# A change to a kernel

A Trainium2 kernel in raw Bass. Each change is traced through the code before it is run; then its result is given, and at the end why.

## The inputs

From the reference program:

~~~python
kernel_name = 'mk_gnn_ffn_d1_gnn_r8_e2c68f'
~~~

The reference program's inputs, by name, type and shape:

~~~text
x: float32 [1250, 512]
src: int32 [21250]
dst: int32 [21250]
edge_attr_20: float32 [21250, 20]
edge_attr_3: float32 [21250, 3]
edge_weight: float32 [21250]
L0_gnn_W_in2f_s: float32 [128, 128]
L0_gnn_W_in2f_v: float32 [128, 128]
L0_gnn_Wf1: float32 [20, 128]
L0_gnn_bf1: float32 [128]
L0_gnn_Wf2: float32 [128, 768]
L0_gnn_bf2: float32 [768]
L0_gnn_W1_s: float32 [256, 128]
L0_gnn_W1_v: float32 [256, 128]
L0_gnn_W2_s: float32 [128, 128]
L0_gnn_W2_v: float32 [128, 128]
L0_ffn_w_gating: float32 [512, 16]
L0_ffn_w1: float32 [16, 512, 256]
L0_ffn_w2: float32 [16, 256, 512]
~~~

## The kernel

This version passes the check below. Parts that the changes do not touch are left out, as marked.

~~~python
import concourse.bass as bass
from concourse import mybir
from contextlib import ExitStack
import numpy as np
F32 = mybir.dt.float32
BF16 = mybir.dt.bfloat16
I32 = mybir.dt.int32
U32 = mybir.dt.uint32
ALU = mybir.AluOpType
ACT = mybir.ActivationFunctionType
AX = mybir.AxisListType
N = 1250
# ... lines 13 to 16 left out
P = 125
NC = N // P
# ... lines 19 to 39 left out
NE = 16
CW = C + NE
WITHIN = "the smaller of a count of thresholds and the last bucket"
CAP = min(N, N * 4 // NE)
# ... lines 44 to 47 left out
ETILES = (2 * N + NE * (TB - 1)) // TB
ESLOT = 4 * HID + 2 * D
ESLOTS = 14
EBASE = 3584 - ESLOT
EWITHIN = "a place in the ring of experts' weights, worked out from a count of at most 15"
LN2 = float(np.log(2.0))
EPS = 1e-5
Y0 = float(1.0 / np.sqrt(4.0 * np.pi))
Y1 = float(np.sqrt(3.0 / (4.0 * np.pi)))
# ... lines 57 to 69 left out
def build(nc, x_in, src_in, dst_in, ea_in, ev_in, ew_in, win_s, win_v, wf1_in, bf1_in, wf2_in, bf2_in,
          w1s_in, w1v_in, w2s_in, w2v_in, wg_in, we1_in, we2_in, out):
    ctx = ExitStack()
    with ctx:
        def sb(name, shape, dt=F32):
            return ctx.enter_context(nc.sbuf_tensor(name, shape, dt))
        def sem(name):
            return ctx.enter_context(nc.semaphore(name))
# ... lines 78 to 96 left out
        iota_f = sb("iota_f", [128, 256])
# ... lines 98 to 107 left out
        part_f = sb("part_f", [128, 1])
# ... lines 109 to 128 left out
        gate_w = front(C, [4, NE])
        w2T = front(C, [2, C])
        x = sb("x", [P, NC, D])
        stats = sb("stats", [P, NC, 6])
        ln_t = sb("ln_t", [P, 6, NC])
        rstd = sb("rstd", [P, NC])
        shift = sb("shift", [P, NC])
        xn = sb("xn", [P, 2, D])
        xT = sb("xT", [128, 2, 4 * P])
        tab_sb = front(P, [2, 4, CW])
        xw_parts = front(P, [NC, 4, NE])
        xw = sb("xw", [P, NC, NE])
        lg = sb("lg", [P, NC, NE])
        lg_v = sb("lg_v", [P, NE])
        assert NB * 4 * C == 5 * ESLOT
        agg = region.rearrange("p (b m) -> p b m", b=NB)
        o = 0
        ea = region[0:P, o:o + EC * NRBF].rearrange("p (k f) -> p k f", f=NRBF)
        o += EC * NRBF
        ind_flat = region[0:P, o:o + NB * EC]
        ind = ind_flat.rearrange("p (b k) -> p b k", b=NB)
        o += NB * EC
        incl_flat = region[0:P, o:o + NB * EC]
        incl = incl_flat.rearrange("p (b k) -> p b k", b=NB)
        assert o + NB * EC <= NB * 4 * C
        bin_reset = carve(work)(P, [NB, EC])
        ev = front(P, [EC, 3])
        ew = front(P, [EC])
        src_i = front(P, [EC], I32)
        dst_i = front(P, [EC], I32)
        srcf = front(P, [EC])
        bucketf = front(P, [EC])
        lane_f = front(P, [EC])
        lane_half = front(P, [EC])
        tile_f = front(P, [EC])
        cnt = sb("cnt", [P, 8, NB])
        cnt_i = sb("cnt_i", [P, NB], I32)
        early = carve(shared)
        rec_all = early(P, [EC, REC])
        nrm = early(P, [4, EC])
        sq = front(P, [EC, 3])
        slot_i = early(P, [3, EC], I32)
        lane_oh = early(P, [2, KS, 128], BF16)
        tile_oh = early(P, [2, KS, WIDE])
        idx_all = sb("idx_all", [128, SLOTCOLS], U32)
        idx_f = sb("idx_f", [128, 2 * WIDE])
        cum_b = sb("cum_b", [NB, 1])
        cum_le = sb("cum_le", [NB, SLOTCOLS])
        tile_bucket = sb("tile_bucket", [1, SLOTCOLS], I32)
        idx16 = sb("idx16", [128, 4, HALF], U32)
        no_edge = sb("no_edge", [1, REC])
        zero = sb("zero", [128, 4 * C])
        of_work = carve(work)
        rec = of_work(128, [4, HALF, REC])
        rec_u = rec.bitcast(U32)
        onehot = sb("onehot", [128, 8, COLS])
        lanes = sb("lanes", [128, 8, COLS])
        loop = carve(shared)
        xg = loop(128, [8, 4, C])
        fT = of_work(128, [128])
        sp_t = of_work(128, [3, 512])
        h = of_work(128, [2, 512])
        dot = of_work(128, [3, C])
        msg = loop(128, [4, 9, C])
        chunks = carve(shared)
        aT = chunks(C, [2, 8, P])
        sT = sb("sT", [C, 3, P])
        spT = sb("spT", [C, 2, P])
        vT = sb("vT", [C, 2, 3, P])
        tri_b = sb("tri_b", [P, P], BF16)
        ones_b = sb("ones_b", [P, P], BF16)
        tile_iota = sb("tile_iota", [P, ETILES])
        late = carve(part_of_big(EBASE + 11 * ESLOT, 3 * ESLOT))
        g = late(P, [10, NC, NE])
        gs = late(P, [16, NC])
        masks = late(P, [2, NC + 1, NE], BF16)
        elane_oh = late(P, [2, NC, 128])
# ... lines 206 to 218 stand in the diff
        spare_i = sb("spare_i", [128, ETILES], I32)
        sidx = sb("sidx", [128, ETILES], U32)
        landed = sb("landed", [1, ETILES - 1], I32)
        same = sb("same", [1, ETILES - 1])
        order = sb("order", [1, ETILES], I32)
        at_expert = sb("at_expert", [1, ETILES], I32)
        rows = carve(part_of_big(EBASE + 14 * ESLOT, ROWS - 3 * ESLOT))
        xd = rows(128, [XD, D])
        yo = rows(128, [2, D])
        xdT = rows(128, [2, D])
        hidden_rows = carve(part_of_big(0, EBASE))
        hs = hidden_rows(128, [2, HID])
        hT = hidden_rows(128, [2, 2, 128])
        ps = ctx.enter_context(nc.psum_tensor("ps", [128, 8, 512], F32))
        s_sp_tick = sem("s_sp_tick")
        s_pool_tick = sem("s_pool_tick")
        s_pool_step = sem("s_pool_step")
        s_xin = sem("s_xin")
        s_srcin = sem("s_srcin")
        s_evin = sem("s_evin")
        s_eain = sem("s_eain")
        s_win = sem("s_win")
        s_winf = sem("s_winf")
        s_pool_const = sem("s_pool_const")
        s_dve = sem("s_dve")
        s_stats = sem("s_stats")
        s_sqrt = sem("s_sqrt")
        s_norm = sem("s_norm")
        s_nrm2 = sem("s_nrm2")
        s_xn = sem("s_xn")
        s_xnT = sem("s_xnT")
        s_xT = sem("s_xT")
        s_tabmm = sem("s_tabmm")
        s_tabsb = sem("s_tabsb")
        s_tabst = [sem(f"s_tabst{b}") for b in range(2)]
        s_wprep = sem("s_wprep")
        s_recf = sem("s_recf")
        s_recv = sem("s_recv")
        s_rect = sem("s_rect")
        s_reset = sem("s_reset")
        s_zeros = sem("s_zeros")
        s_wf1in = sem("s_wf1in")
        s_rowtot = sem("s_rowtot")
        s_cntmm = sem("s_cntmm")
        s_slotoh = sem("s_slotoh")
        s_lane = sem("s_lane")
        s_bf2 = sem("s_bf2")
        s_bf2T = sem("s_bf2T")
        s_recw = sem("s_recw")
        s_steps = sem("s_steps")
        s_slots = sem("s_slots")
        s_laneoh = sem("s_laneoh")
        s_invmm = sem("s_invmm")
        s_idx = sem("s_idx")
        s_agg0 = sem("s_agg0")
        s_zero = sem("s_zero")
        s_slotv = sem("s_slotv")
        s_slotsum = sem("s_slotsum")
        s_tiles = sem("s_tiles")
        s_idx16 = sem("s_idx16")
        s_recin = [sem(f"s_recin{b}") for b in range(4)]
        s_xgfirst = [sem(f"s_xgfirst{b}") for b in range(2)]
        s_xgrest = [sem(f"s_xgrest{b}") for b in range(2)]
        s_onehot = sem("s_onehot")
        s_lanes = sem("s_lanes")
        s_recT = sem("s_recT")
        s_fT = sem("s_fT")
        s_hmm = sem("s_hmm")
        s_act = sem("s_act")
        s_sp = sem("s_sp")
        s_h = sem("s_h")
        s_w = sem("s_w")
        s_sc = sem("s_sc")
        s_dot = sem("s_dot")
        s_dot3 = sem("s_dot3")
        s_msgv = sem("s_msgv")
        s_msga = sem("s_msga")
        s_scat = sem("s_scat")
        s_acc = sem("s_acc")
        s_cum_b = sem("s_cum_b")
        s_cum_le = sem("s_cum_le")
        s_bucket = sem("s_bucket")
        s_aggT = sem("s_aggT")
        s_aTv = sem("s_aTv")
        s_aTa = sem("s_aTa")
        s_sv = sem("s_sv")
        s_sp1 = sem("s_sp1")
        s_spa = sem("s_spa")
        s_spT = sem("s_spT")
        s_vT = sem("s_vT")
        s_o = sem("s_o")
        s_x1 = sem("s_x1")
        s_yn = sem("s_yn")
        s_xwp = sem("s_xwp")
        s_xw = sem("s_xw")
        s_neg = sem("s_neg")
        s_gatemm = sem("s_gatemm")
        s_gatew = sem("s_gatew")
        s_wwmm = sem("s_wwmm")
        s_ww = sem("s_ww")
        s_lgv = sem("s_lgv")
        s_yst = [sem(f"s_yst{b}") for b in range(2)]
        s_gmax = sem("s_gmax")
        s_gexp = sem("s_gexp")
        s_masks = sem("s_masks")
        s_lateconst = sem("s_lateconst")
        s_sread = sem("s_sread")
# ... lines 326 to 331 stand in the diff
        s_xdT = sem("s_xdT")
        s_xdTsb = sem("s_xdTsb")
        s_hid = sem("s_hid")
        s_hT = sem("s_hT")
        s_eo = sem("s_eo")
        s_hs = sem("s_hs")
        s_hTsb = sem("s_hTsb")
        s_yo = sem("s_yo")
        s_added = [sem(f"s_added{b}") for b in range(2)]
        s_order = sem("s_order")
        s_stored = sem("s_stored")
        s_egate = sem("s_egate")
        s_sidx = sem("s_sidx")
        s_at = sem("s_at")
        block = ctx.enter_context(nc.Block())
        def halves(eng, step):
            for q in range(PEEL):
                step(q, q % 4, q // 4, q // 2)
            with eng.Fori(0, LOOPS) as i:
                for k in range(PEEL, PEEL + 4):
                    step(4 * i + k, k % 4, i + k // 4, 2 * i + k // 2)
            for q in range(HALVES - LAST, HALVES):
                step(q, q % 4, q // 4, q // 2)
        def is_last(q):
            return isinstance(q, int) and q == HALVES
        def beyond(q):
            return isinstance(q, int) and q > HALVES
        def twos(eng, count, step):
            for c in range(2):
                step(c, c, 0)
            with eng.Fori(1, count // 2) as i:
                for b in range(2):
                    step(2 * i + b, b, i)
        def ahead(eng, count, step):
            for c in range(2):
                step(c, c, 0, lambda k: True)
            with eng.Fori(1, count // 2 - 1) as i:
                for b in range(2):
                    step(2 * i + b, b, i, lambda k: True)
            for c in range(count - 2, count):
                step(c, c % 2, c // 2, lambda k, c=c: c + k < count)
        def last_part(b):
            return ps[0:P, 0, 320:320 + CW] if b else ps[0:P, 1, 0:CW]
        def each(count, step):
            for c in range(count):
                step(c, c % 2, c // 2, lambda k, c=c: c + k < count)
        def in_two(eng, to, of, done):
            for rows in (slice(0, SPLIT), slice(SPLIT, P)):
                eng.dma_start(to[rows], of[rows]).then_inc(done, 16)
        @block.sync
        def _(sp):
            in_two(sp, src_i, src_in.rearrange("(p k) -> p k", k=EC), s_srcin)
            in_two(sp, x[:], x_in.rearrange("(c p) d -> p c d", p=P), s_xin)
            in_two(sp, ev, ev_in.rearrange("(p k) i -> p k i", k=EC), s_evin)
            in_two(sp, ew, ew_in.rearrange("(p k) -> p k", k=EC), s_evin)
            in_two(sp, dst_i, dst_in.rearrange("(p k) -> p k", k=EC), s_evin)
            sp.dma_start(wf2_raw, wf2_in[:, 0:4 * C]).then_inc(s_win, 16)
            sp.dma_start(bf2_raw[:].rearrange("c (h o) -> c h o", o=2),
                         bf2_in[0:4 * C].rearrange("(h c o) -> c h o", h=2, o=2)).then_inc(s_win, 16)
            sp.dma_start(w1_raw[:, 0, :, :], w1s_in.rearrange("(f t) c -> f t c", t=2)).then_inc(s_win, 16)
            sp.dma_start(w1_raw[:, 1, :, :], w1v_in.rearrange("(f t) c -> f t c", t=2)).then_inc(s_win, 16)
            sp.dma_start(w2_raw[:, 0, :], w2s_in).then_inc(s_win, 16)
            sp.dma_start(w2_raw[:, 1, :], w2v_in).then_inc(s_win, 16)
            in_two(sp, ea, ea_in.rearrange("(p k) f -> p k f", k=EC), s_eain)
            def store_tab(c, b, n):
                wait_apart(sp, s_tabsb, c + 1, s_sp_tick)
                sp.dma_start(node_tab[bass.ds(P * c, SPLIT), :].rearrange("p (m d) -> p m d", m=4),
                             tab_sb[0:SPLIT, b, :, 0:C]).then_inc(s_tabst[b], 16)
                sp.dma_start(node_tab[bass.ds(P * c + SPLIT, P - SPLIT), :].rearrange("p (m d) -> p m d", m=4),
                             tab_sb[SPLIT:P, b, :, 0:C]).then_inc(s_tabst[b], 16)
            twos(sp, NC, store_tab)
            sp.wait_ge(s_recf, NC)
            sp.wait_ge(s_recw, 1)
            sp.wait_ge(s_recv, 1)
            for rows in (slice(0, SPLIT), slice(SPLIT, P)):
# ... lines 407 to 410 left out
            sp.dma_start(agg, zero[:].unsqueeze(1).broadcast_to([128, NB, 4 * C])).then_inc(s_agg0, 16)
# ... lines 412 to 457 left out
        def _(pool):
            pc = [0]
            def link(ins):
                pc[0] += 1
                ins.then_inc(s_pool_step, 1)
                pool.wait_ge(s_pool_step, pc[0])
            g_ = nc.gpsimd
            halves_of_edge = edge_w.bitcast(BF16).rearrange("p (k w) -> p k w", w=2)
            g_.iota(iota_f[:], pattern=[[1, 256]], base=0, channel_multiplier=0,
                    allow_small_or_imprecise_dtypes=True).then_inc(s_pool_const, 1)
            g_.iota(part_f[:], pattern=[[1, 1]], base=0, channel_multiplier=1,
# ... lines 469 to 490 left out
            g_.iota(spare_i[:], pattern=[[0, ETILES]], base=N + 1, channel_multiplier=1)
# ... lines 492 to 507 left out
            g_.tensor_copy(rec_all[:, :, R_DST].bitcast(I32), dst_i).then_inc(s_recw, 1)
# ... lines 509 to 525 left out
            g_.tensor_tensor(xw[:], xw_parts[:, :, 0, :], ln_t[:, 5, :].unsqueeze(2).broadcast_to([P, NC, NE]),
# ... lines 527 to 561 left out
            pool.wait_ge(s_eidx, 1)
            for b in range(2):
                pool.wait_ge(s_yst[b], 32 * (NC // 2))
            def gather_tokens(p):
                wait_if(pool, s_xdT, p - XD + 1)
                nc.gpsimd.indirect_dma_start(
                    xd[:, p % XD, :], None, y_tab,
                    bass.IndirectOffsetOnAxis(ap=eidx[:, p:p + 1], axis=0)).then_inc(s_xdin[p % XD], 16)
            def add_rows(p, b):
# ... lines 571 to 576 left out
                nc.gpsimd.indirect_dma_start(
                    out, bass.IndirectOffsetOnAxis(ap=sidx[:, p:p + 1], axis=0),
# ... lines 579 to 581 left out
            pool.wait_ge(s_sidx, 1)
# ... lines 583 to 589 left out
        def _(act):
            chain = [0]
            def link(ins):
                chain[0] += 1
                ins.then_inc(s_act, 1)
                act.wait_ge(s_act, chain[0])
# ... lines 596 to 598 left out
            act.dma_start(winx[:, 1:4, 0:C], win_v.unsqueeze(1).broadcast_to([C, 3, C])).then_inc(s_winf, 16)
# ... lines 600 to 608 left out
            both = 1.0 / np.sqrt(2.0 * C) / np.sqrt(float(C))
            for kind, odd, scale in ((0, 0, Y0), (0, 1, Y1 / np.sqrt(3.0)), (1, 0, Y1), (1, 1, Y0)):
                nc.scalar.mul(w1[:, kind, odd, :], w1_raw[:, kind, odd, :], float(scale * both))
            nc.scalar.mul(w2x[:, 0, 0:C], w2_raw[:, 0, :], float(1.0 / np.sqrt(float(C))))
            nc.scalar.mul(w2x[:, 1:4, 0:C], w2_raw[:, 1:2, :].broadcast_to([C, 3, C]), float(1.0 / np.sqrt(float(C))))
# ... lines 614 to 652 left out
            def lane_step(j, b):
                act.wait_ge(s_invmm, FULL + j - 1)
                for k in range(KS):
                    ins = nc.scalar.activation(lane_oh[:, b, k, :], iota_f[0:P, 0:128], ACT.Sign,
# ... lines 657 to 666 left out
            nc.scalar.copy(gate_w.rearrange("c m e -> c (m e)"), ps[:, 5, 0:4 * NE])
            nc.scalar.copy(w2T.rearrange("c k d -> c (k d)"), ps[:, 5, C:3 * C]).then_inc(s_gatew, 1)
            act.wait_ge(s_wwmm, 1)
            nc.scalar.copy(w2x[:, :, C:CW], ps[:, 5, 3 * C:3 * C + 4 * NE].rearrange("c (m e) -> c m e", m=4)).then_inc(s_ww, 1)
# ... lines 671 to 692 left out
            def weights_of(q, m4, n4):
# ... lines 694 to 697 left out
                for t in range(count):
                    ins = nc.scalar.activation(lanes[:, t, :], iota_f[:, 0:COLS], ACT.Abs, scale=-1.0,
# ... lines 700 to 752 left out
            nc.scalar.activation(tile_iota[:], iota_f[0:P, 0:ETILES], ACT.Copy, bias=1.0, scale=float(TB)).then_inc(s_lateconst, 1)
# ... lines 754 to 767 left out
            def scale(p, b):
                act.wait_ge(s_eo, p + 1)
                wait_if(act, s_added[b], 16 * (p // 2))
                nc.scalar.activation(yo[:, b, :], ps[:, 5 + b, :], ACT.Copy, scale=egate[:, p:p + 1]).then_inc(s_yo, 1)
            relu(0, 0)
            act.wait_ge(s_egate, 1)
# ... lines 774 to 778 left out
        def _(dve):
            chain = [0]
            def link(ins):
                chain[0] += 1
                ins.then_inc(s_dve, 1)
                dve.wait_ge(s_dve, chain[0])
# ... lines 785 to 807 left out
            link(v.tensor_tensor(ind, bucketf.unsqueeze(1).broadcast_to([P, NB, EC]),
                                 iota_f[0:P, 0:NB].unsqueeze(2).broadcast_to([P, NB, EC]), ALU.is_equal))
# ... lines 810 to 828 left out
            v.engine_nop().then_inc(s_tiles, 1)
# ... lines 830 to 835 left out
            link(v.tensor_scalar(cum_b[:], ps[0:NB, 0, 64:65], float(LAG), None, ALU.add))
            v.tensor_scalar(cum_le[:], iota_f[0:NB, 0:SLOTCOLS], cum_b[:, 0:1], None, ALU.is_ge).then_inc(s_cum_le, 1)
            link(v.scalar_tensor_tensor(slot_i[:, 0, :], bucketf, -float(P), srcf, ALU.mult, ALU.add))
# ... lines 839 to 848 left out
            def tile_step(s, b, n, lanes_from=KS_ACT):
                wait_if(dve, s_invmm, s - 1)
                for k in range(KS):
                    col = KS * s + k
                    if k >= lanes_from:
                        v.tensor_scalar(lane_oh[:, b, k, :], iota_f[0:P, 0:128], lane_f[:, bass.ds(col, 1)], None,
                                        ALU.is_equal)
                    ins = v.tensor_scalar(tile_oh[:, b, k, :], iota_f[0:P, 0:WIDE], tile_f[:, bass.ds(col, 1)],
# ... lines 857 to 865 left out
            v.tensor_tensor(rec_all[:, :, R_U:R_U + 3], ev, nrm[:, 2, :].unsqueeze(2).broadcast_to([P, EC, 3]),
# ... lines 867 to 873 left out
            v.scalar_tensor_tensor(idx_all[:, 0:WIDE], parts[:, 0, :], float(EC), idx_f[:, 0:WIDE],
                                   ALU.mult, ALU.add).then_inc(s_idx, 1)
            dve.wait_ge(s_bucket, 1)
            link(v.tensor_scalar(tile_bucket[:], ps[0:1, 0, 128:128 + SLOTCOLS], float(NB - 1), None, ALU.min))
# ... lines 878 to 888 left out
            def messages(q, m4, n4, n2, t):
# ... lines 890 to 898 left out
                v.tensor_tensor(m[:, 0:9:8, :], W[:, 0:2, :], xs[:, 0:1, :].broadcast_to([128, 2, C]),
# ... lines 900 to 903 left out
                v.tensor_tensor(m[:, 1:4, :], W[:, 3:4, :].broadcast_to([128, 3, C]), xs[:, 1:4, :], ALU.mult)
# ... lines 905 to 937 left out
                        accumulate(HALF * q + t - LAG, (t - LAG) % HALF, bucket[t])
            halves(dve, step)
            bucket = messages(HALVES, HALVES % 4, HALVES // 4, HALVES // 2, 0)
            for t in range(LAG + 1):
                accumulate(HALF * HALVES + t - LAG, (t - LAG) % HALF, bucket[t])
            def copy_aT(c, b):
                dve.wait_ge(s_aggT, c + 1)
                wait_if(dve, s_sv, c - 1)
                v.tensor_copy(aT[:, b, :, 0:BIG].rearrange("p (h m) n -> p h m n", h=2),
                              ps[:, (2 * c) % 3, :].rearrange("p (m h n) -> p h m n", m=4, h=2)[:, :, :, 0:BIG]).then_inc(s_aTv, 1)
            def copy_vT(c, b):
                dve.wait_ge(s_sv, c + 1)
                wait_if(dve, s_o, c - 1)
                v.tensor_copy(vT[:, b, :, :], ps[:, 4 + c % 3, P:4 * P].rearrange("p (i n) -> p i n", i=3)).then_inc(s_vT, 1)
            def softplus(c, b):
                dve.wait_ge(s_spa, c + 1)
                v.scalar_tensor_tensor(spT[:, b, :], sT[:, 2, :], -LN2, sT[:, 0, :], ALU.add, ALU.add).then_inc(s_spT, 1)
            def add_outputs(c):
                dve.wait_ge(s_o, c + 1)
                xc = x[:, c, :]
                of_v = ps[0:P, 4 + c % 3, 0:3 * CW].rearrange("p (i d) -> p i d", i=3)
                v.tensor_reduce(lg_v[:], of_v[:, :, C:CW].rearrange("p i e -> p e i"), AX.X, ALU.add).then_inc(s_lgv, 1)
                v.tensor_tensor(xc[:, 0:C], xc[:, 0:C], ps[0:P, 3, 0:C], ALU.add)
                dve.wait_ge(s_lgv, c + 1)
                v.tensor_tensor(lg[:, c, :], lg_v[:], ps[0:P, 3, C:CW], ALU.add)
                xv = xc[:, C:D].rearrange("p (d i) -> p i d", i=3)
                v.tensor_tensor(xv, xv, of_v[:, :, 0:C], ALU.add).then_inc(s_x1, 1)
                dve.wait_ge(s_x1, c + 1)
                v.bn_stats(stats[:, c, :], xc).then_inc(s_dve, 1)
            def chunk(c, b, n, more):
                if c:
                    add_outputs(c - 1)
                if more(2):
                    copy_aT(c + 2, b)
                if more(1):
                    copy_vT(c + 1, 1 - b)
                    softplus(c + 1, 1 - b)
            copy_aT(0, 0)
            copy_aT(1, 1)
            copy_vT(0, 0)
            softplus(0, 0)
            each(NC, chunk)
            add_outputs(NC - 1)
            chain[0] += NC
            dve.wait_ge(s_dve, chain[0])
            dve.wait_ge(s_xw, 1)
            norm_scales(1)
            def by_expert(a):
                return a.unsqueeze(2).broadcast_to([P, NC, NE])
            iota_e = iota_f[0:P, 0:NE].unsqueeze(1).broadcast_to([P, NC, NE])
            link(v.tensor_tensor(lg[:], lg[:], xw[:], ALU.add))
            link(v.tensor_reduce(gs[:, 0, :], lg[:], AX.X, ALU.max))
            link(v.tensor_tensor(g[:, 3, :, :], lg[:], by_expert(gs[:, 0, :]), ALU.subtract))
            dve.wait_ge(s_sqrt, 3)
            norm_finish(1)
            dve.wait_ge(s_norm, 2)
            v.tensor_tensor(g[:, 0, :, :], g[:, 3, :, :], by_expert(rstd[:]), ALU.mult).then_inc(s_gmax, 1)
            def first_of(a, same):
                link(v.scalar_tensor_tensor(g[:, 3, :, :], same, -float(NE), iota_e, ALU.mult, ALU.add))
                link(v.tensor_reduce(gs[:, 4 + a, :], g[:, 3, :, :], AX.X, ALU.min))
                link(v.tensor_tensor(masks[:, a, 0:NC, :], g[:, 3, :, :], by_expert(gs[:, 4 + a, :]), ALU.is_equal))
            link(v.memset(masks[:, :, NC, :], 0.0))
            link(v.tensor_tensor(g[:, 2, :, :], lg[:], by_expert(gs[:, 0, :]), ALU.is_equal))
            first_of(0, g[:, 2, :, :])
            dve.wait_ge(s_gexp, 1)
            link(v.scalar_tensor_tensor(g[:, 0, :, :], masks[:, 0, 0:NC, :], 0.0, g[:, 1, :, :], ALU.is_equal, ALU.mult))
            link(v.tensor_reduce(gs[:, 3, :], g[:, 0, :, :], AX.X, ALU.max))
            link(v.tensor_tensor(g[:, 2, :, :], g[:, 0, :, :], by_expert(gs[:, 3, :]), ALU.is_equal))
            first_of(1, g[:, 2, :, :])
            v.engine_nop().then_inc(s_masks, 1)
            link(v.tensor_reduce(gs[:, 0, :], g[:, 1, :, :], AX.X, ALU.add))
            link(v.reciprocal(gs[:, 2, :], gs[:, 0, :]))
            link(v.tensor_tensor(gs[:, 3, :], gs[:, 3, :], gs[:, 2, :], ALU.mult))
            link(v.tensor_tensor(gs[:, 6, :], gs[:, 2, :], gs[:, 3, :], ALU.add))
# ... lines 1012 to 1019 stand in the diff
            def by_choice(a):
                return a.broadcast_to([P, 2, NC, NE])
            link(v.tensor_scalar(kept[:, 1, :], cum[:, 0, NC, :], float(CAP), None, ALU.min))
            link(v.tensor_tensor(g[:, 4:6, :, :], cum[:, :, 0:NC, :], by_choice(kept.unsqueeze(2)), ALU.add))
            link(v.tensor_tensor(tiles_f[:, 0, :], cum[:, 1, NC, :], kept[:, 1, :], ALU.add))
            link(v.tensor_scalar(tiles_i[:, 0, :], tiles_f[:, 0, :], float(CAP), float(TB - 1), ALU.min, ALU.add))
            link(v.tensor_scalar(tiles_i[:, 1, :], tiles_i[:, 0, :], 7, None, ALU.arith_shift_right))
            link(v.tensor_scalar(tiles_f[:, 1, :], tiles_i[:, 1, :], 1.0, float(TB), ALU.max, ALU.mult))
            link(v.tensor_tensor_scan(tiles_f[:, 2, :], ones[0:P, 0:NE], tiles_f[:, 1, :], 1.0, ALU.mult, ALU.add))
            link(v.tensor_tensor(tiles_f[:, 0, :], tiles_f[:, 2, :], tiles_f[:, 1, :], ALU.subtract))
            link(v.scalar_tensor_tensor(g[:, 6:8, :, :], g[:, 4:6, :, :], float(CAP), masks[:, :, 0:NC, :], ALU.is_lt, ALU.mult))
            link(v.tensor_tensor(g[:, 8:10, :, :], g[:, 4:6, :, :],
                                 by_choice(tiles_f[:, 0, :].unsqueeze(1).unsqueeze(1)), ALU.add))
            link(v.tensor_tensor(g[:, 8:10, :, :], g[:, 8:10, :, :], g[:, 6:8, :, :], ALU.mult))
            link(v.tensor_reduce(gs[:, 8:10, :], g[:, 8:10, :, :], AX.X, ALU.add))
            link(v.scalar_tensor_tensor(gs[:, 9, :], gs[:, 3, :], 0.0, gs[:, 9, :], ALU.is_gt, ALU.mult))
            slot1, gate = gs[:, 8:10, :], gs[:, 2:4, :]
            link(v.tensor_scalar(place_i[:, 0, :, :], slot1, -1.0, None, ALU.add))
            link(v.tensor_scalar(place_i[:, 1, :, :], place_i[:, 0, :, :], 127, None, ALU.bitwise_and))
            link(v.tensor_scalar(place_i[:, 2, :, :], place_i[:, 0, :, :], 7, None, ALU.arith_shift_right))
            link(v.tensor_copy(place, place_i[:, 1:3, :, :]))
            dve.wait_ge(s_lateconst, 1)
            for a in range(2):
                link(v.tensor_tensor(elane_oh[:, a, :, :], iota_f[0:P, 0:128].unsqueeze(1).broadcast_to([P, NC, 128]),
# ... lines 1044 to 1054 stand in the diff
            link(v.tensor_reduce(before[:, 0, :], reached, AX.X, ALU.add))
            link(v.tensor_scalar(before[:, 1, :], before[:, 0, :], float(NE - 1), float(ESLOT), ALU.min, ALU.mult))
            link(v.tensor_scalar(before[:, 0, :], before[:, 1, :], float(ESLOT * (ESLOTS - 1)), -float(ESLOT * ESLOTS),
# ... lines 1058 to 1069 stand in the diff
                dve.wait_ge(s_xdT, p + 1)
                wait_if(dve, s_hid, p - 1)
                v.tensor_copy(xdT[:, p % 2, :], ps[:, p % 2, :]).then_inc(s_xdTsb, 1)
            def copy_hT(p):
                dve.wait_ge(s_hT, p + 1)
                wait_if(dve, s_eo, p - 1)
                b = p % 2
                v.tensor_copy(hT[:, b, :, :].rearrange("p a n -> p (a n)"), ps[:, 4, HID * b:HID * b + HID]).then_inc(s_hTsb, 1)
            copy_xd(0)
            copy_xd(1)
            copy_hT(0)
            for p in range(ETILES):
                if p + 2 < ETILES:
                    copy_xd(p + 2)
                if p + 1 < ETILES:
                    copy_hT(p + 1)
        @block.tensor
        def _(pe):
            mm = nc.tensor.matmul
            pe.wait_ge(s_pool_const, 12)
            pe.wait_ge(s_rowtot, 1)
            mm(ps[0:P, 0, 0:NB], tri[:], cnt[:, 0, :], start=True, stop=True)
            mm(ps[0:P, 0, 32:32 + NB], ones[0:P, 0:P], cnt[:, 0, :], start=True, stop=True).then_inc(s_cntmm, 1)
            pe.wait_ge(s_winf, 80)
            def transposes_of_xn(b, bank, signal):
                for m in range(4):
                    part = xn[:, b, 0:C] if m == 0 else xn[:, b, C + m - 1:D:3]
                    ins = nc.tensor.transpose(ps[:, bank, P * m:P * m + P], part, ident[0:P, 0:P])
                ins.then_inc(signal, 1)
            def xn_T(c, b):
                pe.wait_ge(s_xn, c + 1)
                wait_if(pe, s_xT, c - 1)
                transposes_of_xn(b, 6 + b, s_xnT)
            def invert(s, b, lanes_of_act=True):
                pe.wait_ge(s_slotoh, s + 1)
                if lanes_of_act:
                    pe.wait_ge(s_laneoh, s - FULL + 1)
                bank = 1 if lanes_of_act else 3
                for k in range(KS):
                    ins = mm(ps[:, bank, 0:2 * WIDE], lane_oh[:, b, k, :], tile_oh[:, b, k, :].bitcast(BF16),
                             start=isinstance(s, int) and s in (0, FULL) and k == 0,
                             stop=isinstance(s, int) and s == STEPS - 1 and k == KS - 1)
                ins.then_inc(s_invmm, 1)
            def project(c, b, n, more):
                if more(1):
                    xn_T(c + 1, 1 - b)
                pe.wait_ge(s_xT, c + 1)
                wait_if(pe, s_tabsb, c - 1)
                for m in range(4):
                    ins = mm(ps[0:P, 4 + b, CW * m:CW * m + CW] if m < 3 else last_part(b), xT[:, b, P * m:P * m + P],
                             winx[:, m, :], start=True, stop=True)
                ins.then_inc(s_tabmm, 1)
            def slots_of(first, last):
                for c in range(first, last):
                    pe.wait_ge(s_slotv, c + 1)
                    ins = mm(ps[0:P, 2, 0:EC], ident[0:P, 0:P], incl[:, c, :], start=c == 0, stop=c == NB - 1)
                if last == NB:
                    ins.then_inc(s_slotsum, 1)
            pe.wait_ge(s_tiles, 1)
            mm(ps[0:NB, 0, 64:65], cnt[:, 2, :], ident[0:P, 0:1], start=True, stop=True).then_inc(s_cum_b, 1)
            slots_of(0, NB)
            pe.wait_ge(s_cum_le, 1)
            mm(ps[0:1, 0, 128:128 + SLOTCOLS], ones[0:NB, 0:1], cum_le[:], start=True, stop=True).then_inc(s_bucket, 1)
            xn_T(0, 0)
            project(0, 0, 0, lambda k: True)
            for c in range(1, NC):
                project(c, c % 2, c // 2, lambda k, c=c: c + k < NC)
                invert(c - 1, (c - 1) % 2, False)
            invert(NC - 1, (NC - 1) % 2, False)
            pe.wait_ge(s_bf2, 1)
            nc.tensor.transpose(ps[0:12, 2, 256:384], bf2_parts[:].rearrange("c j g -> c (j g)"), ident[:]).then_inc(s_bf2T, 1)
            invert(FULL, 0)
            invert(FULL + 1, 1)
            with pe.Fori(FULL // 2 + 1, STEPS // 2 - 1) as i:
                for b in range(2):
# ... lines 1145 to 1148 left out
            mm(ps[:, 3, 0:2 * WIDE], step_diff[:], idx_f[:], start=False, stop=True).then_inc(s_slots, 1)
# ... lines 1150 to 1154 left out
            gate = ps[:, 5, 0:4 * NE].rearrange("c (m e) -> c m e", m=4)
            mm(gate, ident[:], winx[:, :, C:CW], start=True, stop=False)
            for m in range(4):
                ins = mm(gate, step_diff[:], winx[:, m:m + 1, C:CW].broadcast_to([C, 4, NE]), start=False, stop=m == 3)
            ins.then_inc(s_gatemm, 1)
            pe.wait_ge(s_gatew, 1)
            mm(ps[:, 5, 3 * C:3 * C + NE], w2T[:, 0, :], gate_w[:, 0, :], start=True, stop=True)
            mm(ps[:, 5, 3 * C + NE:3 * C + 4 * NE], w2T[:, 1, :], gate_w[:, 1:4, :].rearrange("c m e -> c (m e)"),
# ... lines 1163 to 1168 left out
            def hidden(q):
                pe.wait_ge(s_fT, q + 1)
                wait_if(pe, s_h, q)
                for t in range(HALF):
                    ins = mm(ps[:, 7, 128 * t:128 * t + 128], wf1[:, t, :], fT, start=True, stop=True)
                ins.then_inc(s_hmm, 1)
            def filters(q, b, t):
# ... lines 1176 to 1178 left out
                mm(ps[:, t % 2, :], h[:, b, 128 * t:128 * t + 128], wf2[:].rearrange("p g c -> p (g c)"),
                   start=True, stop=False)
                mm(ps[:, t % 2, :], ones3[:], bf2_split[:].rearrange("p g c -> p (g c)"),
                   start=False, stop=True).then_inc(s_w, 1)
            def sum_edges(q, m4, t):
# ... lines 1184 to 1189 left out
                for part in range(2):
                    for half in range(2):
                        ins = mm(ps[COLS * half:COLS * half + COLS, 2 + t, 256 * part:256 * part + 256], lanes,
                                 msg[:, t, 4 * half + 2 * part:4 * half + 2 * part + 2, :].rearrange("p m c -> p (m c)"),
                                 start=True, stop=True)
                ins.then_inc(s_scat, 1)
            pe.wait_ge(s_wf1in, 64)
            records(0, 0, 0)
            hidden(0)
            records(1, 1, 0)
            filters(0, 0, 0)
            filters(0, 0, 1)
            pe.wait_ge(s_ww, 1)
            def step(q, m4, n4, n2):
                b = m4 % 2
                hidden(q + 1)
                filters(q, b, 2)
                sum_edges(q, m4, 0)
                filters(q, b, 3)
                sum_edges(q, m4, 1)
                filters(q + 1, 1 - b, 0)
                sum_edges(q, m4, 2)
                if not beyond(q + 2):
                    records(q + 2, (m4 + 2) % 4, n4 + (m4 + 2) // 4)
                if not is_last(q + 1):
                    filters(q + 1, 1 - b, 1)
                sum_edges(q, m4, 3)
            halves(pe, step)
            sum_edges(HALVES, HALVES % 4, 0)
            pe.wait_ge(s_acc, TILES)
            def sums_T(c, b):
                for k in range(2):
                    if k == 0:
                        wait_if(pe, s_aTa, c - 1)
                    else:
                        wait_if(pe, s_aTv, c)
                    for m in range(4):
                        ins = nc.tensor.transpose(ps[:, (2 * c + k) % 3, C * m:C * m + C], agg[:, 2 * c + k, C * m:C * m + C],
                                                  ident[:])
                ins.then_inc(s_aggT, 1)
            def products(c, b):
                pe.wait_ge(s_aTv, c + 1)
                pe.wait_ge(s_aTa, c + 1)
                wait_if(pe, s_x1, c - 2)
                wait_if(pe, s_sread, c)
                mm(ps[:, 7, 0:P], w1[:, 0, 0, :], aT[:, b, 0, :], start=True, stop=False)
                mm(ps[:, 7, 0:P], w1[:, 0, 1, :], aT[:, b, 4, :], start=False, stop=True).then_inc(s_sp1, 1)
                mm(ps[:, 4 + c % 3, P:4 * P], w1[:, 1, 0, :], aT[:, b, 5:8, :].rearrange("p m n -> p (m n)"),
                   start=True, stop=False)
                mm(ps[:, 4 + c % 3, P:4 * P], w1[:, 1, 1, :], aT[:, b, 1:4, :].rearrange("p m n -> p (m n)"),
                   start=False, stop=True).then_inc(s_sv, 1)
            def outputs(c, b):
                pe.wait_ge(s_spT, c + 1)
                pe.wait_ge(s_vT, c + 1)
                wait_if(pe, s_x1, c)
                mm(ps[0:P, 3, 0:CW], spT[:, b, :], w2x[:, 0, :], start=True, stop=True)
                for i in range(3):
                    ins = mm(ps[0:P, 4 + c % 3, CW * i:CW * (i + 1)], vT[:, b, i, :], w2x[:, 1 + i, :], start=True, stop=True)
                ins.then_inc(s_o, 1)
            def chunk(c, b, n, more):
                if more(2):
                    sums_T(c + 2, b)
                if more(1):
                    products(c + 1, 1 - b)
                outputs(c, b)
            sums_T(0, 0)
            sums_T(1, 1)
            products(0, 0)
            each(NC, chunk)
            pe.wait_ge(s_lateconst, 1)
            pe.wait_ge(s_masks, 1)
            cum = ps[0:P, 5, 0:2 * (NC + 1) * NE].rearrange("p (a c e) -> p a c e", a=2, c=NC + 1)
            mm(cum, tri_b[:], masks, start=True, stop=False)
            for c in range(NC):
                ins = mm(cum[:, :, c + 1:NC + 1, :], ones_b[:], masks[:, :, c:c + 1, :].broadcast_to([P, 2, NC - c, NE]),
                         start=False, stop=c == NC - 1)
            ins.then_inc(s_cum, 1)
# ... lines 1267 to 1276 stand in the diff
                for m in range(4):
                    ins = nc.tensor.transpose(ps[:, p % 2, C * m:C * m + C], xd[:, p % XD, C * m:C * m + C], ident[:])
                ins.then_inc(s_xdT, 1)
            def hidden_of(p):
                if p < NE:
                    pe.wait_ge(s_we[p], 32)
                pe.wait_ge(s_xdTsb, p + 1)
                wait_if(pe, s_hs, p - 1)
                at = nc.values_load_multi_w_load_instructions(
                    at_expert[0:1, p:p + 1], engines=[mybir.EngineType.PE], min_val=EBASE,
                    max_val=EBASE + ESLOT * (ESLOTS - 1), skip_runtime_bounds_check_because=EWITHIN)[1][0]
                for m in range(4):
                    ins = mm(ps[:, 2 + p % 2, 0:HID], xdT[:, p % 2, C * m:C * m + C], big[:, bass.ds(at + HID * m, HID)],
                             start=m == 0, stop=m == 3)
                ins.then_inc(s_hid, 1)
                return at
            def hidden_T(p):
                pe.wait_ge(s_hs, p + 1)
                wait_if(pe, s_hTsb, p - 1)
                for a in range(2):
                    ins = nc.tensor.transpose(ps[:, 4, HID * (p % 2) + 128 * a:HID * (p % 2) + 128 * a + 128],
                                              hs[:, p % 2, 128 * a:128 * a + 128], ident[:])
                ins.then_inc(s_hT, 1)
            def outs(p, at):
                pe.wait_ge(s_hTsb, p + 1)
                wait_if(pe, s_yo, p - 1)
                for a in range(2):
                    ins = mm(ps[:, 5 + p % 2, :], hT[:, p % 2, a, :], big[:, bass.ds(at + (4 * HID + D * a), D)],
                             start=a == 0, stop=a == 1)
                ins.then_inc(s_eo, 1)
            pe.wait_ge(s_eidx, 1)
            tokens_T(0)
            tokens_T(1)
            pe.wait_ge(s_at, 1)
            at = hidden_of(0)
            hidden_T(0)
            pe.wait_ge(s_egate, 1)
            for p in range(ETILES):
                at_next = hidden_of(p + 1) if p + 1 < ETILES else None
                if p + 2 < ETILES:
                    tokens_T(p + 2)
                outs(p, at)
                if p + 1 < ETILES:
                    hidden_T(p + 1)
                at = at_next
_INS = ["x", "src", "dst", "edge_attr_20", "edge_attr_3", "edge_weight", "L0_gnn_W_in2f_s", "L0_gnn_W_in2f_v",
        "L0_gnn_Wf1", "L0_gnn_bf1", "L0_gnn_Wf2", "L0_gnn_bf2", "L0_gnn_W1_s", "L0_gnn_W1_v", "L0_gnn_W2_s",
        "L0_gnn_W2_v", "L0_ffn_w_gating", "L0_ffn_w1", "L0_ffn_w2"]
def kernel(**inputs):
    import numpy as _np
    import concourse.bacc as _bacc
    from concourse import mybir as _mybir
    from concourse.bass_utils import run_bass_kernel_spmd as _run
    nc = _bacc.Bacc("TRN2", target_bir_lowering=False, num_devices=1)
    arrays, args = {}, []
    for name in _INS:
        a = _np.ascontiguousarray(inputs[name])
        arrays[f"in_{name}_dram"] = a
        args.append(nc.dram_tensor(f"in_{name}_dram", a.shape, _mybir.dt.from_np(a.dtype), kind="ExternalInput").ap())
    out = nc.dram_tensor("out_dram", (N, D), F32, kind="ExternalOutput").ap()
    build(nc, *args, out)
    r = _run(nc, [arrays], core_ids=[0])
    return r.results[0]["out_dram"]
~~~

## The check

Each version is built for the chip and then run in the instruction-level simulator with its race detector on. The run must end, and the outputs must be finite and agree with the reference within bounds. A version can fail by a data race, a semaphore race, a deadlock, NaN or inf, wrong values, a read of memory that it has not written, or a refusal by the build. The simulator fills memory that was never written with NaN and refuses most reads of bytes that still belong to an earlier tile.

## Change 1, to the kernel above

~~~diff
--- before.py
+++ after.py
@@ -206,13 +206,14 @@
         etile_oh = late(P, [2, NC, 2, ETILES])
         small = carve(part_of_big(0, EBASE))
         etile_eq = small(P, [2, NC, ETILES])
-        kept = small(P, [2, NE])
-        tiles_i = small(P, [2, NE], I32)
-        tiles_f = small(P, [3, NE])
-        place_i = small(P, [3, 2, NC], I32)
-        place = small(P, [2, 2, NC])
+        etile_gate = small(P, [2, NC, ETILES])
+        kept = late(P, [2, NE])
+        tiles_i = late(P, [2, NE], I32)
+        tiles_f = late(P, [3, NE])
+        place_i = late(P, [3, 2, NC], I32)
+        place = late(P, [2, 2, NC])
         before = small(1, [2, ETILES])
-        cp1 = sb("cp1", [P, NC])
+        part1 = sb("part1", [P, 1])
         eidx_f = sb("eidx_f", [128, 2, ETILES])
         eidx = sb("eidx", [128, ETILES], U32)
         egate = sb("egate", [128, ETILES])
@@ -326,6 +327,8 @@
         s_cum = sem("s_cum")
         s_eoh = sem("s_eoh")
         s_einv = sem("s_einv")
+        s_goh = sem("s_goh")
+        s_ginv = sem("s_ginv")
         s_eidx = sem("s_eidx")
         s_we = [sem(f"s_we{e}") for e in range(NE)]
         s_xdin = [sem(f"s_xdin{b}") for b in range(XD)]
@@ -1012,8 +1015,7 @@
             link(v.tensor_scalar(gs[:, 6, :], gs[:, 6, :], 1e-9, None, ALU.add))
             link(v.reciprocal(gs[:, 7, :], gs[:, 6, :]))
             link(v.tensor_tensor(gs[:, 2:4, :], gs[:, 2:4, :], gs[:, 7:8, :].broadcast_to([P, 2, NC]), ALU.mult))
-            link(v.tensor_scalar(cp1[:], iota_f[0:P, 0:NC], float(P), 1.0, ALU.mult, ALU.add))
-            link(v.tensor_scalar(cp1[:], cp1[:], part_f[0:P, 0:1], None, ALU.add))
+            link(v.tensor_scalar(part1[:], part_f[0:P, 0:1], 1.0, None, ALU.add))
             link(v.memset(kept[:, 0, :], 0.0))
             dve.wait_ge(s_cum, 1)
             cum = ps[0:P, 5, 0:2 * (NC + 1) * NE].rearrange("p (a c e) -> p a c e", a=2, c=NC + 1)
@@ -1044,11 +1046,14 @@
                                      place[:, 0, a, :].unsqueeze(2).broadcast_to([P, NC, 128]), ALU.is_equal))
                 link(v.tensor_tensor(etile_eq[:, a, :, :], iota_f[0:P, 0:ETILES].unsqueeze(1).broadcast_to([P, NC, ETILES]),
                                      place[:, 1, a, :].unsqueeze(2).broadcast_to([P, NC, ETILES]), ALU.is_equal))
-                link(v.tensor_tensor(etile_oh[:, a, :, 0, :], etile_eq[:, a, :, :],
-                                     cp1[:].unsqueeze(2).broadcast_to([P, NC, ETILES]), ALU.mult))
-                link(v.tensor_tensor(etile_oh[:, a, :, 1, :], etile_eq[:, a, :, :],
-                                     gate[:, a, :].unsqueeze(2).broadcast_to([P, NC, ETILES]), ALU.mult))
-                v.engine_nop().then_inc(s_eoh, 1)
+                link(v.tensor_scalar(etile_oh[:, a, :, 0, :], etile_eq[:, a, :, :], part1[:, 0:1], None, ALU.mult))
+                v.tensor_tensor(etile_oh[:, a, :, 1, :], etile_eq[:, a, :, :],
+                                iota_f[0:P, 0:NC].unsqueeze(2).broadcast_to([P, NC, ETILES]), ALU.mult).then_inc(s_eoh, 1)
+            v.tensor_tensor(etile_gate[:], etile_eq[:], gate.unsqueeze(3).broadcast_to([P, 2, NC, ETILES]),
+                            ALU.mult).then_inc(s_goh, 1)
+            dve.wait_ge(s_einv, 1)
+            link(v.scalar_tensor_tensor(eidx_f[:, 0, :], ps[:, 6, ETILES:2 * ETILES], float(P), ps[:, 6, 0:ETILES], ALU.mult, ALU.add))
+            v.tensor_scalar(eidx[:], eidx_f[:, 0, :], -1.0, 0.0, ALU.add, ALU.max).then_inc(s_eidx, 1)
             reached = g[0:1, 0:6, :, :].rearrange("p a c e -> p (a c e)")[:, 0:ETILES * NE].rearrange("p (t e) -> p t e", e=NE)
             link(v.tensor_tensor(reached, tile_iota[0:1, :].unsqueeze(2).broadcast_to([1, ETILES, NE]),
                                  tiles_f[0:1, 2:3, :].broadcast_to([1, ETILES, NE]), ALU.is_ge))
@@ -1058,12 +1063,10 @@
                                  ALU.is_ge, ALU.mult))
             link(v.tensor_tensor(before[:, 0, :], before[:, 0, :], before[:, 1, :], ALU.add))
             v.tensor_scalar(at_expert[:], before[:, 0, :], float(EBASE + ESLOT), None, ALU.add).then_inc(s_at, 1)
-            dve.wait_ge(s_einv, 1)
-            link(v.tensor_scalar(eidx_f[:, 0, :], ps[:, 6, 0:ETILES], -1.0, None, ALU.add))
-            v.tensor_scalar(eidx[:], eidx_f[:, 0, :], 0.0, None, ALU.max).then_inc(s_eidx, 1)
-            v.tensor_copy(egate[:], ps[:, 6, ETILES:2 * ETILES]).then_inc(s_egate, 1)
-            link(v.scalar_tensor_tensor(eidx_f[:, 1, :], eidx_f[:, 0, :], 0.0, spare_i[:], ALU.is_lt, ALU.mult))
-            v.tensor_tensor(sidx[:], eidx_f[:, 0, :], eidx_f[:, 1, :], ALU.add).then_inc(s_sidx, 1)
+            link(v.scalar_tensor_tensor(eidx_f[:, 1, :], eidx_f[:, 0, :], 0.5, spare_i[:], ALU.is_lt, ALU.mult))
+            v.scalar_tensor_tensor(sidx[:], eidx_f[:, 0, :], -1.0, eidx_f[:, 1, :], ALU.add, ALU.add).then_inc(s_sidx, 1)
+            dve.wait_ge(s_ginv, 1)
+            v.tensor_copy(egate[:], ps[:, 7, 0:ETILES]).then_inc(s_egate, 1)
             link(v.tensor_tensor(same[:], before[:, 1, 1:ETILES], before[:, 1, 0:ETILES - 1], ALU.is_equal))
             v.scalar_tensor_tensor(order[:, 1:ETILES], same[:], -16.0, landed[:], ALU.mult, ALU.add).then_inc(s_order, 1)
             def copy_xd(p):
@@ -1267,10 +1270,16 @@
             for a in range(2):
                 pe.wait_ge(s_eoh, a + 1)
                 for c in range(NC):
-                    ins = mm(ps[:, 6, 0:2 * ETILES], elane_oh[:, a, c, :],
-                             etile_oh[:, a, c, :, :].rearrange("p w t -> p (w t)"),
+                    ins = mm(ps[:, 6, 0:2 * ETILES], elane_oh[:, a, c, :].bitcast(BF16)[:, 1:256:2],
+                             etile_oh[:, a, c, :, :].rearrange("p w t -> p (w t)").bitcast(BF16)[:, 1:4 * ETILES:2],
                              start=a == 0 and c == 0, stop=a == 1 and c == NC - 1)
             ins.then_inc(s_einv, 1)
+            pe.wait_ge(s_goh, 1)
+            for a in range(2):
+                for c in range(NC):
+                    ins = mm(ps[:, 7, 0:ETILES], elane_oh[:, a, c, :], etile_gate[:, a, c, :],
+                             start=a == 0 and c == 0, stop=a == 1 and c == NC - 1)
+            ins.then_inc(s_ginv, 1)
             def tokens_T(p):
                 pe.wait_ge(s_xdin[p % XD], 16 * (p // XD + 1))
                 wait_if(pe, s_xdTsb, p - 1)
~~~

### Trace

1. The hunks in the diff's order.
- Carving: `etile_gate` is added to `small`; `kept`, `tiles_i`, `tiles_f`, `place_i`, `place` move from `small` to `late`; `before` shifts inside `small`; `cp1` becomes `part1` [P,1].
- Semaphores `s_goh` and `s_ginv` are added.
- DVE constants: `part1` = partition + 1.
- DVE one-hots: `etile_oh[...,0,:]` carries part+1 and `[...,1,:]` carries the chunk number; `etile_gate` is new; the `s_einv` wait and the `eidx` work move before `reached`, reading bank 6.
- DVE later: `sidx` has a new form; `egate` reads bank 7 after `s_ginv`.
- PE: the bank 6 matmuls use strided bf16 views; a gate group of 20 matmuls goes to bank 7.

2. Space. The widths in use give C=128, D=512, HID=256, TB=128, so `ESLOT` = 1024+1024 = 2048 words and `EBASE` = 1536. `ETILES` = (2500+16*127)//128 = 35.
- `late` holds 3*2048 = 6144 words. `g` 10*10*16=1600, `gs` 160, `masks` 352 bf16 = 176, `elane_oh` 2560, `etile_oh` 1400: 5896 words. The moved tiles add 32+32+48+60+40 = 212. The total is 6108 words, 24432 of 24576 bytes.
- `small` holds 1536 words: 700+700+70 = 1470, or 5880 of 6144 bytes. Both fit, barring rounding in the unseen `carve`.

3. First writes in the moved places. `kept[:, 0, :]` is memset before the cum wait, and `kept[:, 1, :]` is written before `by_choice(kept...)`. `tiles_i`, `tiles_f`, `place_i` and `place` are each written by a linked DVE op before their reads. `part1` is written by a linked op and `part_f` exists already. No read precedes its write.

4. Do `etile_eq` and `etile_gate` collide with `hs`/`hT`, words 0 to 1023 of the same region? `hs` is written after `s_hid`. PE posts that after the gate matmuls in its queue, and the Trainium skill's page on TensorE states that matmuls start and complete in program order. DVE finishes reading `etile_eq` before `s_goh`, which PE awaited. `before` occupies 1400 to 1469, above `hT`. Closed by `pe.wait_ge(s_goh, 1)`.

5. Strided bf16 operands. `elane_oh[:, a, c, :].bitcast(BF16)[:, 1:256:2]` gives 128 elements, the high halves of fp32 0 or 1. The moving view `[:, 1:4 * ETILES:2]` gives indices 1,3,...,139, which is 70 elements. Part+1 is at most 125 and the chunk at most 9, both exact in bf16's eight significant bits. Odd bf16 starts are 2-byte aligned. The output is 70 fp32 columns of bank 6. Truncation loses nothing.

6. Accumulation flags. Bank 6 starts at a=0,c=0 and stops at a=1,c=9. The gate group then starts in bank 7 with fp32 operands [125,128] and [125,35]. Bank 7 was last used by `products` for softplus. PE's `outputs(9)` waits `s_spT` 10, which follows `s_spa` 10. The exact ACT read lines are left out, but no printed line reads bank 7 afterwards except `egate`. Bank 6 is read by DVE after `s_einv` while PE writes bank 7: different banks.

7. One-hot trips. For a=0, `etile_eq` is linked, the first `etile_oh` op is linked, and the second increments `s_eoh` to 1. For a=1 it reaches 2. PE waits 1 and then 2. `iota_f[0:P, 0:NC].unsqueeze(2)` gives the chunk along axis 1, as needed. `gate.unsqueeze(3).broadcast_to([P, 2, NC, ETILES])` matches `etile_gate`. `s_einv` does not depend on `s_at`, nor does `s_goh` or `s_ginv`, so moving the wait makes no cycle.

8. The index arithmetic as intended. For token 1249, c=9 and part=124: 9*125+125 = 1250, minus 1 gives 1249. An empty slot gives 0, then -1, then max 0 gives 0. `sidx` for an empty slot is 0-1+(N+1+lane) = N+lane, the same as before. For token 0 the value 1 is not below 0.5, so `sidx` = 0. The formula is right if both operands are read.

9. Operands of the new combining op: `v.scalar_tensor_tensor(eidx_f[:, 0, :], ps[:, 6, ETILES:2 * ETILES], float(P), ps[:, 6, 0:ETILES], ALU.mult, ALU.add)`. Both `in0` and `in1` are tensor inputs in PSUM. The float is an immediate, and neither tensor is a pointer scalar. The Trainium skill's PSUM page allows a VectorE instruction at most one tensor input from PSUM; given two, the second is read as zeros with no error on the chip. The old code read a single PSUM tensor here. The printed neighbours keep to one each: `lg_v` in SBUF plus `ps[0:P, 3, C:CW]`, and `cum` plus `kept`. This operand pair is not legal.

10. Consequence of step 9. If a rule check sees the instruction, the build refuses it. If the second read gives zeros, token 1249 becomes 1125-1 = 1124 and every token of chunk 0 becomes empty, so gathers and scatters go to wrong rows with finite values. Which of the two happens depends on the builder, but the breach itself is certain on every schedule.

11. The weight loads into slots 11 to 13 overlay `late`. Expert e sits at slot (e+1)%14, so experts 10 to 12 overwrite `g`, `elane_oh` and the moved tiles. `elane_oh` is now read after `s_einv`, and `tiles_f` after `s_eidx`. The loads' waits are in left-out lines. Waiting on `s_egate` would cover both readers, since `egate` follows `reached` on DVE and `s_ginv` from PE. Waiting only on `s_eidx`, or on `s_einv` with `s_at`, would leave a race. The printed lines do not settle this.

12. Weighing. Space, flags, bf16 views, waits and index arithmetic hold. The double PSUM input of step 9 is certain and is met at the build if operands are checked there; wrong values would be the second form. The possible overlay race of step 11 rests on unseen lines and ranks below. The forecast is a refusal of the instruction with two PSUM inputs.

Verdict before the run: the build refuses it (chance of passing: 24 in 100).

### Result

The version was refused by the build.

~~~text
AssertionError: scalar_tensor_tensor: in0 and in1 cannot both be in PSUM; an instruction reads at most one non-scalar input from PSUM (copy one to SBUF first)
  line 1346, in kernel: build(nc, *args, out)
  line 781, in build: @block.vector
  line 1055, in _: link(v.scalar_tensor_tensor(eidx_f[:, 0, :], ps[:, 6, ETILES:2 * ETILES], float(P), ps[:, 6, 0:ETILES], ALU.mult, ALU.add))
~~~

## Trying a fix

Step 9 found this fault: the message's `in0` and `in1`, at line 1055, are `ps[:, 6, ETILES:2 * ETILES]` and `ps[:, 6, 0:ETILES]`. One must reach SBUF first; `eidx_f[:, 1, :]` is free until the `sidx` work. No other printed line the change adds pairs two PSUM inputs.

~~~diff
--- before.py
+++ after.py
@@ -1053,5 +1053,6 @@
                             ALU.mult).then_inc(s_goh, 1)
             dve.wait_ge(s_einv, 1)
-            link(v.scalar_tensor_tensor(eidx_f[:, 0, :], ps[:, 6, ETILES:2 * ETILES], float(P), ps[:, 6, 0:ETILES], ALU.mult, ALU.add))
+            link(v.tensor_copy(eidx_f[:, 1, :], ps[:, 6, 0:ETILES]))
+            link(v.scalar_tensor_tensor(eidx_f[:, 0, :], ps[:, 6, ETILES:2 * ETILES], float(P), eidx_f[:, 1, :], ALU.mult, ALU.add))
             v.tensor_scalar(eidx[:], eidx_f[:, 0, :], -1.0, 0.0, ALU.add, ALU.max).then_inc(s_eidx, 1)
             reached = g[0:1, 0:6, :, :].rearrange("p a c e -> p (a c e)")[:, 0:ETILES * NE].rearrange("p (t e) -> p t e", e=NE)
~~~

Each instruction now reads one PSUM tensor. Both are linked, so the copy lands before the sum reads it, and the sum ends before `eidx_f[:, 1, :]` is rewritten for `sidx`. No space is added, and `link` counts its own tick. The main risk is the overlay of step 11: loads that wait only on `s_eidx` or `s_einv` could overwrite `g`, `tiles_f` or `elane_oh` too early. A pass is somewhat more likely than not. Chance of passing: 62 in 100.

The patched version passed the check.

The pass confirms that one PSUM tensor per instruction was all the build lacked, and that neither the layout nor the waits hid a second fault that the check finds; the patched version was not run on a chip. The patch cures the fault. It keeps the two sums, the early `s_eidx` and the separate gate group, at the price of one copy. The overlay risk in the forecast rested on left-out waits and did not show.

## Why change 1 failed

One Vector instruction may take at most one tensor input from PSUM; the build asserts it, and the Trainium skill's PSUM page states it. Before the change one sum held the whole token number, so `eidx_f` came from a single PSUM tensor and an immediate. Splitting that number into two sums, which must be combined, removed this protection. The refusal comes when the instruction is constructed, before any order of events matters.

On a chip. The build refuses this version, so no program exists and nothing reaches a chip.

The trace in hindsight. Step 9 decided it, by quoting the combining line and counting its PSUM tensors.

The result settles the doubt of step 10: the builder does check this pair and refuses it. The wrong-values branch was not run.

Step 4 leaned on the unprinted body of `relu` for when `hs` is written, step 2 on the unseen `carve`, and step 6 on unprinted reads by the Scalar engine. Step 11 left a possible overlay race on unprinted waits. The patched version has the same layout and passed with the race detector on, so that doubt closes for the simulator.

To carry over. When a change adds a Vector instruction or moves one of its operands, count its tensor inputs that lie in PSUM; a pointer scalar does not count. More than one breaks the rule, even when both lie in the same bank, as they did here.
